# A change to a kernel

A Trainium2 kernel in raw Bass. Each change is traced through the code before it is run; then its result is given, and at the end why.

## The inputs

From the reference program:

~~~python
kernel_name = 'mk_decoder_postln_d4_seqx_r8_2b7f1e'
~~~

The reference program's inputs, by name, type and shape:

~~~text
x: float32 [8, 56, 256]
ctx_512: float32 [8, 1500, 64]
L0_attn_Wq: float32 [256, 2048]
L0_attn_Wk: float32 [256, 1024]
L0_attn_Wv: float32 [256, 1024]
L0_attn_Wg: float32 [256, 8]
L0_attn_Wc: float32 [2048, 256]
L0_attn_bc: float32 [256]
L0_xattn_Wq: float32 [2048, 256]
L0_xattn_w_kc_q: float32 [16, 128, 192]
L0_xattn_w_kc_kv: float32 [16, 128, 64]
L0_xattn_W_qr: float32 [16, 192, 64]
L0_xattn_W_kr: float32 [16, 64, 64]
L0_xattn_Wo: float32 [256, 2048]
L0_ffn_w_router: float32 [256, 128]
L0_ffn_w_gate: float32 [256, 1024]
L0_ffn_w_up: float32 [256, 1024]
L0_ffn_w_down: float32 [128, 256]
L0_ffn_amplitudes: float32 [128, 8, 2]
L0_ffn_expert_scale: float32 [128]
L0_ffn_shared_w_gate: float32 [256, 256]
L0_ffn_shared_w_up: float32 [256, 256]
L0_ffn_shared_w_down: float32 [256, 256]
L1_attn_q_weight: float32 [256, 256]
L1_attn_k_weight: float32 [256, 256]
L1_attn_v_weight: float32 [256, 256]
L1_attn_o_weight: float32 [256, 256]
L1_attn_q_bias: float32 [256]
L1_attn_k_bias: float32 [256]
L1_attn_v_bias: float32 [256]
L1_attn_o_bias: float32 [256]
L1_xattn_Wq: float32 [256, 256]
L1_xattn_Wkv_expand: float32 [512, 64]
L1_xattn_Wout: float32 [256, 256]
L1_ffn_router_w: float32 [16, 256]
L1_ffn_router_bias: float32 [16]
L1_ffn_Wu: float32 [16, 256, 128]
L1_ffn_Wg: float32 [16, 256, 128]
L1_ffn_Wd: float32 [16, 128, 256]
L1_ffn_Su: float32 [1, 256, 256]
L1_ffn_Sg: float32 [1, 256, 256]
L1_ffn_Sd: float32 [1, 256, 256]
L2_attn_q_w: float32 [256, 256]
L2_attn_kv_w: float32 [128, 256]
L2_attn_c_w: float32 [256, 256]
L2_xattn_Wq: float32 [2048, 256]
L2_xattn_w_kc_q: float32 [16, 128, 192]
L2_xattn_w_kc_kv: float32 [16, 128, 64]
L2_xattn_W_qr: float32 [16, 192, 64]
L2_xattn_W_kr: float32 [16, 64, 64]
L2_xattn_Wo: float32 [256, 2048]
L2_ffn_gate_w: float32 [8, 256]
L2_ffn_w_gate: float32 [8, 128, 256]
L2_ffn_w_up: float32 [8, 128, 256]
L2_ffn_w_down: float32 [8, 256, 128]
L2_ffn_sh_gate: float32 [256, 256]
L2_ffn_sh_up: float32 [256, 256]
L2_ffn_sh_down: float32 [256, 256]
L2_ffn_se_gate_w: float32 [1, 256]
L3_attn_norm_w: float32 [256]
L3_attn_wq: float32 [2048, 256]
L3_attn_wk: float32 [2048, 256]
L3_attn_wv: float32 [2048, 256]
L3_attn_wo: float32 [256, 2048]
L3_attn_qA: float32 [16, 256]
L3_attn_qB: float32 [2048, 16]
L3_attn_kA: float32 [16, 256]
L3_attn_kB: float32 [2048, 16]
L3_attn_vA: float32 [16, 256]
L3_attn_vB: float32 [2048, 16]
L3_attn_oA: float32 [16, 2048]
L3_attn_oB: float32 [256, 16]
L3_xattn_Wq: float32 [2048, 256]
L3_xattn_w_kc_q: float32 [16, 128, 192]
L3_xattn_w_kc_kv: float32 [16, 128, 64]
L3_xattn_W_qr: float32 [16, 192, 64]
L3_xattn_W_kr: float32 [16, 64, 64]
L3_xattn_Wo: float32 [256, 2048]
L3_ffn_router_w: float32 [8, 256]
L3_ffn_wg: float32 [8, 256, 176]
L3_ffn_wu: float32 [8, 256, 176]
L3_ffn_wd: float32 [8, 176, 256]
L3_ffn_sg: float32 [256, 352]
L3_ffn_su: float32 [256, 352]
L3_ffn_sd: float32 [352, 256]
~~~

## The kernel

This version passes the check below. Parts that the changes do not touch are left out, as marked.

~~~python
import concourse.bass as bass
from concourse import mybir
from contextlib import ExitStack
F32 = mybir.dt.float32
ALU = mybir.AluOpType
ACT = mybir.ActivationFunctionType
AX = mybir.AxisListType
B, T, D = 8, 56, 256
TP = 64
NT = B * T
J = B // 2
KT = D // 128
# ... lines 13 to 17 left out
        self.handle = handle
        self.base = 0
        self.n = 0
    def next(self):
        self.n += 1
        return self.handle, 1
    def at(self, k):
        return self.base + k
    def last(self):
        return self.base + self.n
class Core:
# ... lines 29 to 49 left out
        self.ps = ctx.enter_context(nc.psum_tensor("ps", [128, 8, 512], F32))
        self.loaded = {}
        self.shared, self.taken = [], 0
    def at(self, off, n, parts=128):
        assert off + n <= ARENA, (off, n)
        return self.arena[0:parts, off:off + n]
    def sem(self, name):
        return Sem(self.ctx.enter_context(self.nc.semaphore(name)))
    def stage_sem(self):
        if self.taken == len(self.shared):
            self.shared.append(self.sem("stage_%d" % self.taken))
        self.taken += 1
        sem = self.shared[self.taken - 1]
        sem.base, sem.n = sem.base + sem.n, 0
        return sem
    def load(self, eng, group, items):
        if group not in self.loaded:
            self.loaded[group] = self.sem("load_" + group)
# ... lines 68 to 86 left out
                halves = [(dst[n], self.dram[name][n]) for n in (slice(0, 112), slice(112, LP))]
            for to, src in halves:
                eng.dma_start(to, src).then_inc(self.loaded[group].handle, 16)
                self.loaded[group].n += 16
class Stage:
    def __init__(self, c, name):
        self.c, self.name = c, name
        c.taken = 0
        self.copied_dve, self.copied_act = c.stage_sem(), c.stage_sem()
        self.dve_chain = c.stage_sem()
        self.act_chain = c.stage_sem()
        self.y_done = c.stage_sem()
        self.var_ready = c.stage_sem()
        self.std_ready = c.stage_sem()
        self.factored = c.stage_sem()
        self.normed_dve = c.stage_sem()
# ... lines 103 to 112 stand in the diff
        if self.copied_dve.base:
            eng.wait_ge(self.copied_dve.handle, self.copied_dve.base)
            eng.wait_ge(self.copied_act.handle, self.copied_act.base)
def keep_busy(c, bank, n, rhs=None, cols=512):
    rhs = c.ctx_feat[:, 0, :] if rhs is None else rhs
    for _ in range(n):
        c.nc.tensor.matmul(c.ps[:, bank, 0:cols], c.ident[:], rhs[:, 0:cols], start=True, stop=True, skip_group_check=True)
def y_of(c, s, j):
    bank, half = s.y[j]
    return c.ps[:, bank, half * D:(half + 1) * D]
def next_residual(c, j):
    bank, half = Y_BANKS[j]
    c.nc.tensor.matmul(c.ps[:, bank, half * D:(half + 1) * D], c.ident[:], c.x_tok[:, j, :], start=half == 0, stop=False,
                       skip_group_check=True)
Y_BANKS = [(0, 0), (0, 1), (1, 0), (1, 1)]
def residual(c, s, js=range(J)):
    for j in js:
        c.nc.tensor.matmul(y_of(c, s, j), c.ident[:], c.x_tok[:, j, :], start=s.y[j][1] == 0, stop=False,
                           skip_group_check=True)
def norm_statistics(c, s, dve, js):
    for j in js:
        dve.wait_ge(s.y_done.handle, s.y_done.at(1 + max(i for i in range(J) if s.y[i][0] == s.y[j][0])))
        if s.summed:
            c.nc.vector.bn_stats(c.stats[:, j, :], y_of(c, s, j)).then_inc(*s.dve_chain.next())
        else:
            c.nc.vector.tensor_tensor(c.x_tok[:, j, :], y_of(c, s, j), c.x_tok[:, j, :], ALU.add).then_inc(*s.dve_chain.next())
            dve.wait_ge(s.dve_chain.handle, s.dve_chain.last())
            c.nc.vector.bn_stats(c.stats[:, j, :], c.x_tok[:, j, :]).then_inc(*s.dve_chain.next())
    dve.wait_ge(s.dve_chain.handle, s.dve_chain.last())
    for j in js:
        c.nc.vector.bn_aggr(c.mv[:, j, :], c.stats[:, j, :]).then_inc(*s.var_ready.next())
def norm_factors(c, s, dve, js):
    a, b = js[0], js[-1] + 1
    dve.wait_ge(s.var_ready.handle, s.var_ready.at(b))
    dve.wait_ge(s.std_ready.handle, s.std_ready.at(s.groups.index(js) + 1))
    c.nc.vector.reciprocal(c.rstd[:, a:b], c.std[:, a:b]).then_inc(*s.dve_chain.next())
    dve.wait_ge(s.dve_chain.handle, s.dve_chain.last())
    if any(j in s.by_act for j in js):
        c.nc.vector.scalar_tensor_tensor(out=c.shift[:, a:b], in0=c.mv[:, a:b, 0], scalar=-1.0, in1=c.rstd[:, a:b],
                                         op0=ALU.mult, op1=ALU.mult).then_inc(*s.factored.next())
def norm_apply(c, s, j):
    c.nc.vector.tensor_scalar(s.dest[:, j, :], y_of(c, s, j) if s.summed else c.x_tok[:, j, :], c.mv[:, j, 0:1],
                              c.rstd[:, j:j + 1], ALU.subtract, ALU.mult).then_inc(*s.normed_dve.next())
def turned(c, s, j):
    return c.ps[:, s.turn_at[j], 0:D].rearrange("p (k b t) -> p k b t", k=KT, b=2)
def norm_vector(c, s, dve, last, groups=None):
    if s.stats_first:
        for js in s.groups:
            norm_statistics(c, s, dve, js)
    for js in s.groups if groups is None else groups:
        if not s.stats_first:
            norm_statistics(c, s, dve, js)
        norm_factors(c, s, dve, js)
        for j in js:
            if j not in s.by_act:
                norm_apply(c, s, j)
    if groups is None and not last:
# ... lines 170 to 176 stand in the diff
                for k in range(KT):
                    c.nc.vector.tensor_scalar(c.x_feat[:, k, 2 * j:2 * j + 2, :], turned(c, s, j)[:, k], s.rms[:, k:k + 1], None,
                                              ALU.mult).then_inc(*s.copied_dve.next())
                continue
            c.nc.vector.tensor_copy(c.x_feat[:, :, 2 * j:2 * j + 2, :], turned(c, s, j)).then_inc(*s.copied_dve.next())
def norm_scalar(c, s, act, last):
    c.nc.scalar.activation(c.warm[:], c.eps[:], ACT.Sqrt).then_inc(*s.act_chain.next())
    if s.stats_first:
        for js in s.groups:
            a, b = js[0], js[-1] + 1
            act.wait_ge(s.var_ready.handle, s.var_ready.at(b))
            c.nc.scalar.activation(c.std[:, a:b], c.mv[:, a:b, 1], ACT.Sqrt, bias=c.eps[:]).then_inc(*s.std_ready.next())
    for n, js in enumerate(s.groups):
        a, b = js[0], js[-1] + 1
        act.wait_ge(s.var_ready.handle, s.var_ready.at(b))
        if s.stats_first:
            pass
        elif s.rms is None:
            c.nc.scalar.activation(c.std[:, a:b], c.mv[:, a:b, 1], ACT.Sqrt, bias=c.eps[:]).then_inc(*s.std_ready.next())
        else:
            c.nc.scalar.activation(c.std[:, a:b], c.mv[:, a:b, 1], ACT.Sqrt, bias=c.eps2[:, 0:1], scale=1.0 + 1e-6).then_inc(*s.std_ready.next())
            c.nc.scalar.activation(c.std2[:, a:b], c.mv[:, a:b, 1], ACT.Sqrt, bias=c.eps2[:, 1:2], scale=0.25).then_inc(*s.act_chain.next())
        mine = [j for j in js if j in s.by_act]
        if mine:
            act.wait_ge(s.factored.handle, s.factored.at(n + 1))
        for j in mine:
            c.nc.scalar.activation(s.dest[:, j, :], y_of(c, s, j) if s.summed else c.x_tok[:, j, :], ACT.Identity,
                                   bias=c.shift[:, j:j + 1], scale=c.rstd[:, j:j + 1]).then_inc(*s.normed_act.next())
    act.wait_ge(s.std_ready.handle, s.std_ready.last())
# ... lines 206 to 212 stand in the diff
            for k in range(KT):
                c.nc.scalar.activation(c.x_feat[:, k, 2 * j:2 * j + 2, :], turned(c, s, j)[:, k], ACT.Copy,
                                       scale=s.rms[:, k:k + 1]).then_inc(*s.copied_act.next())
            continue
        c.nc.scalar.copy(c.x_feat[:, :, 2 * j:2 * j + 2, :], turned(c, s, j)).then_inc(*s.copied_act.next())
def norm_turn(c, s, pe, j):
    done, mates = (s.normed_act, s.by_act) if j in s.by_act else (s.normed_dve, [i for i in range(J) if i not in s.by_act])
    pe.wait_ge(done.handle, done.at(mates.index(j) + 1))
    for k in range(KT):
        t = c.nc.tensor.transpose(c.ps[:, s.turn_at[j], k * 128:(k + 1) * 128], s.dest[:, j, k * 128:(k + 1) * 128], c.ident[:])
# ... lines 223 to 228 stand in the diff
    keep_busy(c, s.idle_bank, 1, None, 256)
    for j in s.order:
        norm_turn(c, s, pe, j)
    if s.ahead:
        for j in range(J):
            next_residual(c, j)
    else:
        keep_busy(c, s.idle_bank, 1, None, 256)
def norm_store(c, s, sp, out):
    rows = out.rearrange("(j h) t d -> h t j d", h=2)
    sp.wait_ge(s.normed_dve.handle, s.normed_dve.at(J - len(s.by_act)))
    sp.wait_ge(s.normed_act.handle, s.normed_act.at(len(s.by_act)))
    stored = s.sem("stored")
    for h in range(2):
        sp.dma_start(rows[h], c.x_tok[h * TP:h * TP + T, :, :]).then_inc(stored.handle, 16)
    sp.wait_ge(stored.handle, stored.at(32))
def valid(ap):
    return ap.rearrange("p (b t) -> p b t", b=B)
# ... lines 247 to 263 left out
def l0_attention(c, prefetch):
# ... lines 265 to 279 left out
    gate = c.at(30464, 1792)
# ... lines 281 to 293 left out
    rotated = s.sem("rotated")
    projected = s.sem("projected")
    out_act = s.sem("copied_act")
    out_dve = s.sem("copied_dve")
    padded, biased = s.sem("padded"), s.sem("biased")
    gates_in, lg_exp, lg_in, lg_ln, masked_in = (s.sem(x) for x in ("gates", "lg_exp", "lg_in", "lg_ln", "masked"))
    diffs, gate_exp, gate_in = s.sem("diffs"), s.sem("gate_exp"), s.sem("gate_in")
    scored, squared, a_in, summed, rs_in, diag_in, spread_mm, rn_in, weighed, y_in, projected_y = (
        s.sem(x) for x in ("scored", "squared", "a_in", "summed", "rs_in", "diag_in", "spread_mm", "rn_in",
# ... lines 303 to 312 left out
    def copy_out(n):
        kind, i = banks[n]
        bank = c.ps[:, 2 + n % 6, :]
        if kind == "k":
            return kT[:, i, :, 0:T], valid(bank[:, 0:NT])
        if kind == "q":
            return qT[:, i, :, :], valid(bank[:, 0:NT])
# ... lines 320 to 358 left out
    def _(pe):
# ... lines 360 to 367 left out
        for n, (kind, i) in enumerate(banks):
# ... lines 369 to 372 left out
            if kind == "context":
                if i == 3:
                    keep_busy(c, 0, 3, wq[:, 0, :])
# ... lines 376 to 391 left out
            if n in GATES_AT:
                i = GATES_AT.index(n)
# ... lines 394 to 460 left out
    def _(act):
# ... lines 462 to 468 left out
        for n in range(1, NB, 2):
            act.wait_ge(projected.handle, projected.at(n + 1))
            nc.scalar.copy(*copy_out(n)).then_inc(*out_act.next())
            if n in GATES_AT:
                i = GATES_AT.index(n)
                act.wait_ge(diffs.handle, diffs.at(i + 1))
                for e in range(2):
                    nc.scalar.activation(gate[:, (2 * i + e) * 448:(2 * i + e + 1) * 448], c.ps[:, e, 0:448],
# ... lines 477 to 493 left out
    def _(dve):
# ... lines 495 to 517 left out
        for n in range(0, NB, 2):
            dve.wait_ge(projected.handle, projected.at(n + 1))
            nc.vector.tensor_copy(*copy_out(n)).then_inc(*out_dve.next())
            if n in ROTATE_AT:
                j = ROTATE_AT.index(n)
# ... lines 523 to 538 left out
        g3 = gate.rearrange("p (a t) -> p a t", t=T)
        nc.vector.tensor_tensor(g3, g3, causal.unsqueeze(1).broadcast_to([128, GH * J, T]), ALU.mult).then_inc(*s.dve_chain.next())
        dve.wait_ge(s.dve_chain.handle, s.dve_chain.last())
        g4 = gate.rearrange("p (g j o t) -> p g j o t", g=GH, j=J, o=1)
# ... lines 543 to 593 left out
def cross_attention(c, name, o, rope, now, prefetch):
    nc, s = c.nc, Stage(c, name)
    s.summed, s.groups, s.by_act = False, [range(0, 3), range(3, 4)], [0, 1]
    s.y, s.turn_at, s.idle_bank, s.order = [(0, 0), (0, 1), (1, 0), (4, 0)], (2, 3, 5, 7), 6, range(J)
# ... lines 598 to 629 left out
    wide_mm, wide_in = [s.sem("wide_mm_%d" % r) for r in range(2)], s.sem("wide_in")
    kz_mm, kz_in, fold_mm, fold_in = s.sem("kz_mm"), s.sem("kz_in"), s.sem("fold_mm"), s.sem("fold_in")
    hk_mm, hk_in, lat_mm, lat_in, wide_act = (s.sem(x) for x in ("hk_mm", "hk_in", "lat_mm", "lat_in", "wide_act"))
    big2_mm, big3_mm, prod2_in, prod3_in, rot2_in, rot3_in = (
        s.sem(x) for x in ("big2_mm", "big3_mm", "prod2_in", "prod3_in", "rot2_in", "rot3_in"))
    scored, lowered, exped, recip, normed = (
        [s.sem(x + "_%d" % e) for e in range(2)] for x in ("scored", "lowered", "exped", "recip", "normed"))
    maxed, turned_lo, turned_hi, d_in, a_in, pv_mm, kept, ct_in, ct_last = (
        s.sem(x) for x in ("maxed", "turned_lo", "turned_hi", "d_in", "a_in", "pv_mm", "kept", "ct_in", "ct_last"))
    cm_mm, padded = s.sem("cm_mm"), s.sem("padded")
    cm_act, cm_dve = s.sem("cm_act"), s.sem("cm_dve")
# ... lines 641 to 671 left out
    def _(sp):
# ... lines 673 to 675 left out
        if not rope:
            sp.wait_ge(wide_in.handle, wide_in.at(4))
# ... lines 678 to 701 left out
    def _(pe):
# ... lines 703 to 706 left out
        def wide(g):
            for i in range(4):
                for e in range(2):
                    for r in range(2):
# ... lines 711 to 714 left out
                        if i == 3 and e == 1:
                            m.then_inc(*wide_mm[r].next())
# ... lines 717 to 725 left out
        def first(h):
# ... lines 727 to 732 left out
        def second(p):
# ... lines 734 to 739 left out
            if p == 0:
                pe.wait_ge(wide_in.handle, wide_in.at(8))
# ... lines 742 to 752 left out
        def third(p):
            pe.wait_ge(wide_in.handle, wide_in.at(4 * (p // 4) + 4))
# ... lines 755 to 764 left out
        def fold_kz(g):
            pe.wait_ge(wide_in.handle, wide_in.at(2 * (g // 2) + 2))
# ... lines 767 to 783 left out
        def folded(p):
            pe.wait_ge(fold_in.handle, fold_in.at(p // 2 + 1))
            if p < 2:
                pe.wait_ge(wide_in.handle, wide_in.at(4))
# ... lines 788 to 793 left out
        def score(i, k):
# ... lines 795 to 805 left out
            for e in range(2):
# ... lines 807 to 811 left out
                elif k == score_order(i)[-1]:
                    m.then_inc(*scored[1].next())
        if rope:
            first(0)
            wide(0)
            first(1)
            pe.wait_ge(wide_in.handle, wide_in.at(4))
            pe.wait_ge(wide_act.handle, wide_act.at(4))
            wide(1)
            for p in range(NH // 2):
                if p == 4:
                    arrived("_next")
                second(p)
                if p < NH // 2 - 1:
                    first(2 * p + 2)
                if p > 0:
                    third(p - 1)
                if p < NH // 2 - 1:
                    first(2 * p + 3)
# ... lines 831 to 841 left out
        else:
            for t in range(8):
                if t < 2:
                    wide(t)
                if t == 1:
                    keep_busy(c, 4, 1, None, 256)
                if 1 <= t <= 4:
                    fold_kz(t - 1)
                if t == 1:
                    keep_busy(c, 4, 1)
                if t == 2:
                    arrived("_next")
                    keep_busy(c, 5, 1)
                if t == 3:
                    keep_busy(c, 5, 1, None, 256)
# ... lines 857 to 918 left out
        for i in range(1, NU):
            for k in range(3):
                score(i, k)
            if i == 1:
                pe.wait_ge(cm_act.handle, cm_act.at(3))
                keep_busy(c, 6, 1)
                keep_busy(c, 6, 1, None, 256)
# ... lines 926 to 937 left out
        for j in range(3):
            norm_turn(c, s, pe, j)
# ... lines 940 to 942 left out
        pe.wait_ge(s.var_ready.handle, s.var_ready.at(J))
        keep_busy(c, s.idle_bank, 1, None, 256)
        norm_turn(c, s, pe, 3)
        next_residual(c, 3)
    @block.scalar
    def _(act):
        s.begin(act)
        nc.scalar.activation(c.warm[:], c.eps[:], ACT.Exp).then_inc(*s.act_chain.next())
        def place(p):
            act.wait_ge(lat_mm.handle, lat_mm.at(p + 1))
            for r in range(2):
                for e in range(2):
                    nc.scalar.copy(q2[e * 64:(e + 1) * 64, :, (2 * p + r + 8 * e) % NH, :],
                                   valid(c.ps[r * 64:(r + 1) * 64, 6 + p % 2, 0:NT])[:, e::2, :]).then_inc(*lat_in.next())
        if rope:
            for h in range(NH):
# ... lines 959 to 962 left out
                if h < 2:
                    act.wait_ge(wide_mm[1].handle, wide_mm[1].at(h + 1))
# ... lines 965 to 987 left out
        def exp(i, e):
            act.wait_ge(lowered[e].handle, lowered[e].at(i + 1))
            if i == 0 and not rope:
                act.wait_ge(wide_in.handle, wide_in.at(4))
# ... lines 992 to 994 left out
        def copy_turned(i, k, r):
            done = turned_hi if r else turned_lo
            act.wait_ge(done.handle, done.at(3 * i + turn_order(i).index(k) + 1))
# ... lines 998 to 1013 left out
    def _(dve):
        s.begin(dve)
        def wide_out(g):
            for r in range(2):
                dve.wait_ge(wide_mm[r].handle, wide_mm[r].at(g + 1))
                nc.vector.tensor_copy(zr[:, g, r], c.ps[0:DH, wide_bank(g, r), :].rearrange("p (i n) -> p i n", i=4)).then_inc(*wide_in.next())
# ... lines 1020 to 1023 left out
        if rope:
            for g in range(2):
                dve.wait_ge(wide_mm[0].handle, wide_mm[0].at(g + 1))
                dve.wait_ge(padded.handle, padded.at(1))
                for to, frm in z_parts(g, 0):
                    nc.vector.tensor_copy(to, frm).then_inc(*wide_in.next())
            for p in range(NH // 2):
# ... lines 1031 to 1042 left out
                big3 = valid(c.ps[:, big3_bank(p), 0:NT])
# ... lines 1044 to 1110 left out
        norm_vector(c, s, dve, False, s.groups[:1])
        keep_last(NU - 1)
        dve.wait_ge(ct_last.handle, ct_last.last())
        norm_vector(c, s, dve, False, s.groups[1:])
        norm_out(c, s, dve)
class Experts:
    def __init__(self, cols, experts, top, chunks, gate_tiles, gate, up, down, downs, router, extra, width, tiles):
        self.cols, self.experts, self.top, self.chunks = cols, experts, top, chunks
        self.hidden, self.gate, self.up, self.down, self.downs = gate_tiles, gate, up, down, downs
        self.router, self.extra, self.width, self.tiles = router, extra, width, tiles
def feed_forward(c, name, f, now, prefetch, store=None, meanwhile=None):
    nc, s = c.nc, Stage(c, name)
    kind, E, last = name[:2], f.experts, store is not None
    mixing = kind == "L0"
    wg = c.at(f.gate, KT * f.hidden).rearrange("p (k n) -> p k n", k=KT)
    wu = c.at(f.up, KT * f.hidden).rearrange("p (k n) -> p k n", k=KT)
# ... lines 1127 to 1134 stand in the diff
    R = (experts + 3) // 4
    combT = c.at(W + 1920, NT)
    wideT = [c.at(W + (1920 + 448 * r if r < 2 else 3680 + 448 * r), NT) for r in range(R)]
    if mixing:
        wideT = wideT[1:] + [c.at(W + 4576, NT)]
        comb = c.at(22256, 512).rearrange("p (j e) -> p j e", j=J)
        mixed = c.at(22000, 256).rearrange("p (r m) -> p r m", r=R)
    else:
        comb = c.at(22000, J * R * 128).rearrange("p (j r m) -> p j r m", j=J, r=R)
    tiles = [c.at(at, NT) for at in f.tiles]
    cand = c.at(W + 2880, J * (E + 8)).rearrange("p (j e) -> p j e", j=J)
    left = c.at(W + 3424, J * (E + 8)).rearrange("p (j e) -> p j e", j=J)
    ex = c.at(W + 3968, J * E).rearrange("p (j e) -> p j e", j=J)
    top8 = c.at(W + 4480, J * 8).rearrange("p (j e) -> p j e", j=J)
    small = c.at(W + 4512, 32)
    mix = c.at(W + 4544, 32)
    logits, expin, exped, comb_in, comb_t, combT_in = (
# ... lines 1152 to 1158 stand in the diff
    def of_chunk(n):
        k = f.chunks[n][2]
        a, b = (min((128 * k + p) // f.width, experts - 1) for p in (0, 127))
        return [(b, 128)] + ([(a, f.width * (a + 1) - 128 * k)] if a != b else [])
    def bank(n):
        return 2 + 3 * (n % 2)
    block = c.block
    @block.sync
    def _(sp):
        s.begin(sp)
        if now:
            c.load(sp, name + "_late", now)
        prefetch(sp)
        if last:
            norm_store(c, s, sp, store)
    @block.gpsimd
    def _(pool):
# ... lines 1176 to 1178 left out
        nc.gpsimd.memset(mixed if mixing else comb, 0.0).then_inc(*padded.next())
        nc.gpsimd.memset(cand[:, :, E:E + 8], -3.0e38).then_inc(*padded.next())
        pool.wait_ge(padded.handle, padded.at(4))
        for i, n in enumerate(weighted):
            if i >= len(tiles):
                pool.wait_ge(hid_in.handle, hid_in.at(weighted[i - len(tiles)] + 1))
            tile = tiles[i % len(tiles)]
            for step, (e, rows) in enumerate(of_chunk(n)):
                pool.wait_ge(wide_in.handle, wide_in.at(e // 4 + 1))
# ... lines 1188 to 1190 left out
                nc.gpsimd.partition_broadcast(tile[0:rows], wideT[e // 4][row:row + 1], channels=rows).then_inc(
                    *(bc_in if step + 1 == len(of_chunk(n)) else bc_half).next())
    @block.tensor
    def _(pe):
# ... lines 1195 to 1197 left out
            for k in range(KT):
                m = nc.tensor.matmul(c.ps[:, 7, j * f.cols:(j + 1) * f.cols], c.x_feat[:, k, 2 * j:2 * j + 2, :],
                                     wr[:, k, :], start=(k == 0), stop=(k == KT - 1))
        m.then_inc(*logits.next())
        def arrived_late():
            if now:
                pe.wait_ge(c.loaded[name + "_late"].handle, 16 * c.expect[name + "_late"])
        def gate_up(n):
            if n - 1 > 0:
                if n - 2 in weighted:
                    pe.wait_ge(prod_in.handle, prod_in.at(weighted.index(n - 2) + 1))
                else:
                    pe.wait_ge(hid_in.handle, hid_in.at(n - 1))
            m_ = f.chunks[n][0]
            for i, w in enumerate((wg, wu)):
# ... lines 1213 to 1218 stand in the diff
                pe.wait_ge(wide_in.handle, wide_in.at(r - 1))
            bank = c.ps[:, 7 - 3 * (r % 2), :]
            if mixing:
                m = nc.tensor.matmul(bank[:, 0:NT], mixed[:, r, :], combT, start=True, stop=True)
            else:
# ... lines 1224 to 1233 stand in the diff
        gate_up(0)
        gate_up(1)
        if mixing:
            down(0)
            gate_up(2)
            down(1)
        pe.wait_ge(comb_in.handle, comb_in.at(1))
        if mixing:
            for j in range(J):
                t = nc.tensor.transpose(c.ps[:, 7, j * 128:(j + 1) * 128], comb[:, j, :], c.ident[:])
            t.then_inc(*comb_t.next())
            gate_up(3)
            pe.wait_ge(combT_in.handle, combT_in.at(1))
        widen(0)
        widen(1)
# ... lines 1249 to 1260 stand in the diff
        s.begin(act)
        act.wait_ge(expin.handle, expin.at(1))
        nc.scalar.activation(ex, ex, ACT.Exp).then_inc(*exped.next())
        act.wait_ge(exped.handle, exped.last())
        if f.cols > E:
            act.wait_ge(expin.handle, expin.at(2))
            nc.scalar.activation(small[:, 24:28].rearrange("p (j o) -> p j o", j=J),
                                      c.ps[:, 7, 0:J * f.cols].rearrange("p (j e) -> p j e", j=J)[:, :, E:E + 1],
                                      ACT.Exp, scale=-1.0).then_inc(*exped.next())
# ... lines 1270 to 1276 stand in the diff
            act.wait_ge(silu_in.handle, silu_in.last())
        norm_scalar(c, s, act, last)
    @block.vector
    def _(dve):
        s.begin(dve)
        V = nc.vector
        dve.wait_ge(c.loaded[name].handle, 16 * c.expect[name])
        dve.wait_ge(padded.handle, padded.at(4))
        spr = lambda ap: ap.unsqueeze(2).broadcast_to([128, J, E])
        if mixing:
            amp = c.at(f.extra, 16)
            scale = c.at(f.extra + 16, 1)
            V.tensor_tensor(amp, amp, amp, ALU.mult).then_inc(*s.dve_chain.next())
            dve.wait_ge(s.dve_chain.handle, s.dve_chain.last())
            V.tensor_reduce(mix[:, 0:8], amp.rearrange("p (k two) -> p k two", two=2), AX.X, ALU.add).then_inc(*s.dve_chain.next())
# ... lines 1292 to 1297 left out
            dve.wait_ge(s.dve_chain.handle, s.dve_chain.last())
            V.tensor_scalar(mix[:, 0:8], mix[:, 0:8], mix[:, 8:9], scale, ALU.mult, ALU.mult).then_inc(*s.dve_chain.next())
            dve.wait_ge(s.dve_chain.handle, s.dve_chain.last())
            V.tensor_copy(mixed.rearrange("p r (g m) -> p r g m", g=4)[:, :, :, 0],
                          mix[:, 0:8].rearrange("p (r g) -> p r g", r=R)).then_inc(*s.dve_chain.next())
            dve.wait_ge(s.dve_chain.handle, s.dve_chain.last())
        def product(n):
            m_ = f.chunks[n][0]
            dve.wait_ge(silu_in.handle, silu_in.at(n + 1))
            sl = silu[n % 2][0:m_]
            V.tensor_tensor(sl, c.ps[0:m_, bank(n) + 1, 0:NT], sl, ALU.mult).then_inc(*prod_in.next())
        def gated(n):
            m_ = f.chunks[n][0]
            dve.wait_ge(silu_in.handle, silu_in.at(n + 1))
            if n - 1 > 0:
                dve.wait_ge(down_mm.handle, down_mm.at(n - 1))
# ... lines 1314 to 1320 stand in the diff
                dve.wait_ge(prod_in.handle, prod_in.at(i + 1))
                dve.wait_ge(bc_in.handle, bc_in.at(i + 1))
                V.tensor_tensor(h, valid(tiles[i % len(tiles)][0:m_]), valid(sl), ALU.mult).then_inc(*hid_in.next())
            else:
                V.tensor_tensor(h, valid(up), valid(sl), ALU.mult).then_inc(*hid_in.next())
            if meanwhile is not None and n >= 2:
                meanwhile(s, dve, n - 2)
        dve.wait_ge(logits.handle, logits.at(1))
        lg = c.ps[:, 7, 0:J * f.cols].rearrange("p (j e) -> p j e", j=J)[:, :, 0:E]
        V.tensor_reduce(small[:, 0:4], lg, AX.X, ALU.max).then_inc(*s.dve_chain.next())
        dve.wait_ge(s.dve_chain.handle, s.dve_chain.last())
        V.tensor_tensor(ex, lg, spr(small[:, 0:4]), ALU.subtract).then_inc(*expin.next())
        dve.wait_ge(expin.handle, expin.last())
        if kind == "L1":
            bias = c.at(f.extra, 16)
            V.tensor_tensor(cand[:, :, 0:E], lg, bias.unsqueeze(1).broadcast_to([128, J, E]), ALU.add).then_inc(*s.dve_chain.next())
            dve.wait_ge(s.dve_chain.handle, s.dve_chain.last())
        elif not mixing:
# ... lines 1339 to 1341 left out
        if mixing:
# ... lines 1343 to 1348 left out
        if mixing:
# ... lines 1350 to 1357 left out
        if mixing:
# ... lines 1359 to 1362 left out
        V.tensor_tensor(ex, cand[:, :, 0:E] if mixing else ex, left[:, :, 0:E], ALU.mult).then_inc(*s.dve_chain.next())
# ... lines 1364 to 1378 left out
        if mixing:
# ... lines 1380 to 1386 left out
        if mixing:
# ... lines 1388 to 1391 left out
        def wide_out(r):
            dve.wait_ge(wide_mm.handle, wide_mm.at(r + 1))
            bank = c.ps[:, 7 - 3 * (r % 2), :]
            V.tensor_copy(valid(wideT[r]), valid(bank[:, 0:NT]) if mixing else
                          bank.rearrange("p (b t) -> p b t", b=B)[:, :, 0:T]).then_inc(*wide_in.next())
        if 0 in weighted:
            product(0)
            wide_out(0)
        for n in range(2 if mixing else 0, N):
            if mixing and n == 2:
# ... lines 1402 to 1404 left out
            if n == 0 and n not in weighted:
                wide_out(0)
            if not mixing and n + 1 < R:
                wide_out(n + 1)
        norm_vector(c, s, dve, last)
class SmallHeads:
    def __init__(self, c, s, base, hd, scale, mask, v_at=None, residual_in=None, part_at=None, k_at=None):
        self.residual_in, self.compact, self.after_first = residual_in, None, None
        s.y, s.turn_at, s.idle_bank = [(2, 0), (2, 1), (3, 0), (4, 0)], (0, 1, 5, 7), 6
        s.groups, s.stats_first = [range(0, 3), range(3, 4)], True
# ... lines 1415 to 1435 left out
        self.freed, self.halved, self.eighths, self.reduced = (s.sem(x) for x in ("freed", "halved", "eighths", "reduced"))
        (self.scored, self.shifted, self.exped, self.turned, self.t_act, self.ctx_mm, self.summed, self.ctx_in,
         self.ctx_t, self.ctxT_in, self.padded, self.q_in, self.k_in, self.v_in) = (s.sem(i) for i in range(14))
# ... lines 1439 to 1460 left out
    def tensor(self, pe, q_steps, k_steps, v_steps):
# ... lines 1462 to 1467 left out
        def scores(g):
            if g == 1:
                keep_busy(c, 6, 2 if self.mask is None else 1)
                pe.wait_ge(self.shifted.handle, self.shifted.at(1))
            k, m_ = divmod(2 * g, self.nm)
# ... lines 1473 to 1480 left out
            elif g > 0:
                pe.wait_ge(freed.handle, freed.at(last))
            for b in range(B):
                for i in range(4):
                    m = nc.tensor.matmul(
                        c.ps[(b % 2) * TP:(b % 2 + 1) * TP, 2 + i, 0:NT]
                        .rearrange("p (e j t) -> p e j t", e=2, t=T)[:, :, b // 2, :],
                        self.q[32 * i:32 * i + 32, k, b, :], self.k[32 * i:32 * i + 32, m_:m_ + 2, k, b, 0:T],
# ... lines 1489 to 1500 left out
        def context(g):
            if g == 0 and v_steps > 0:
                pe.wait_ge(self.v_in.handle, self.v_in.at(v_steps))
            for i in range(4):
                pe.wait_ge(self.t_act.handle, self.t_act.at(4 * g + i + 1))
                for e in range(2):
                    k, m_ = divmod(2 * g + e, self.nm)
                    f = k * 128 + 32 * i + m_ * self.hd
# ... lines 1509 to 1534 left out
        keep_busy(c, 5, 1, None, 256)
    def vector(self, dve):
        c, s, V = self.c, self.s, self.c.nc.vector
# ... lines 1538 to 1586 left out
    def scalar(self, act):
# ... lines 1588 to 1598 left out
        for k in range(KT):
            act.wait_ge(self.ctx_t.handle, self.ctx_t.at(k + 1))
            turned = c.ps[:, 6 + k, :].rearrange("p (b t) -> p b t", b=B)
            if self.compact is not None:
                A.copy(valid(self.compact[:, k * NT:(k + 1) * NT]), turned[:, :, 0:T]).then_inc(*self.ctxT_in.next())
# ... lines 1604 to 1612 left out
CH, CL = NT // 32, 32
# ... lines 1614 to 1617 left out
def quantise(c, s, dve, tm_in, tmax_in, source, src, res, cb, small, cb_in, done):
    V = c.nc.vector
    r3 = res.rearrange("p (n l) -> p n l", l=CL)
    s3 = src.rearrange("p (n l) -> p n l", l=CL)
    N = KT * CH
    f = lambda i: small[:, i * N:(i + 1) * N]
    mx, mn, cmax, sc, inv = (f(i) for i in range(5))
    small_at = 8 * N
# ... lines 1626 to 1631 left out
    spread = lambda ap: ap.unsqueeze(2).broadcast_to([128, N, CL])
    for k in range(KT):
        at = slice(k * CH, (k + 1) * CH)
# ... lines 1635 to 1647 left out
    V.tensor_tensor(tm, cmax[:, 0:CH], cmax[:, CH:N], ALU.max).then_inc(*tm_in.next())
# ... lines 1649 to 1660 left out
    V.scalar_tensor_tensor(out=by_k(sc), in0=by_k(sc), scalar=2.0, in1=thr[:, :, 0].unsqueeze(1).broadcast_to([128, KT, CH]),
                           op0=ALU.mult, op1=ALU.max).then_inc(*s.dve_chain.next())
# ... lines 1663 to 1678 left out
def quantise_weights(c, s, dve, step):
    V = c.nc.vector
# ... lines 1681 to 1688 left out
    elif step == 1:
# ... lines 1690 to 1692 left out
    elif step == 2:
        V.tensor_tensor(wq4, w, wsc[:, 8:16].unsqueeze(2).broadcast_to([128, 8, D]), ALU.mult).then_inc(*s.dve_chain.next())
    elif step == 3:
        V.tensor_scalar(wq4, wq4, MAGIC, MAGIC, ALU.add, ALU.subtract).then_inc(*s.dve_chain.next())
    elif step == 4:
        V.tensor_scalar(wq4, wq4, 7.0, -8.0, ALU.min, ALU.max).then_inc(*s.dve_chain.next())
    elif step == 5:
        V.tensor_tensor(wq4, wq4, wsc[:, 0:8].unsqueeze(2).broadcast_to([128, 8, D]), ALU.mult).then_inc(*s.dve_chain.next())
    dve.wait_ge(s.dve_chain.handle, s.dve_chain.last())
def l1_attention(c, now, prefetch):
# ... lines 1703 to 1706 left out
    W = 15700
    wq4 = c.at(WQ4_AT, 2048).rearrange("p (w n) -> p w n", n=D)
    wqT = c.at(W + 2048, 2048).rearrange("p (w k n) -> p w k n", w=4, k=KT)
    W += 4096
    SRC_AT = W
    src, res, cbx = (c.at(W + i * 2 * NT, 2 * NT) for i in range(3))
    W += 6 * NT
    small = c.at(W, 320)
    cb = c.at(W + 320, 28)
    W += 376
    vT = c.at(W, 1024).rearrange("p (k b t) -> p k b t", k=KT, b=B)
    W += 1024
    biased = s.sem("biased")
    at = SmallHeads(c, s, W, 8, 8 ** -0.5, None, None, biased, part_at=SRC_AT)
    at.compact = src
    resP = at.p.rearrange("p i e t -> p (i e t)")[:, 0:1024].rearrange("p (k b t) -> p k b t", k=KT, b=B)
    cbP = at.p.rearrange("p i e t -> p (i e t)")[:, 1024:2048].rearrange("p (k b t) -> p k b t", k=KT, b=B)
    tm_in, tmax_in, cb_in, cbx_in, cbp_in, quant, wt_mm, wt_in, proj, got, vt_in, v_mm, resp_in = (
        s.sem(x) for x in ("tm_in", "tmax_in", "cb_in", "cbx_in", "cbp_in", "quant", "wt_mm", "wt_in", "proj", "got", "vt_in", "v_mm",
                           "resp_in"))
    x_mm, x_in = s.sem("x_mm"), s.sem("x_in")
# ... lines 1728 to 1768 left out
    def _(pe):
# ... lines 1770 to 1778 left out
        for k in range(KT):
            pe.wait_ge(cbx_in.handle, cbx_in.at(k + 1))
            for n in range(6):
                w_, m_ = (1, 0, 2)[n // 2], n % 2
                nc.tensor.matmul(c.ps[:, 2 + n, 0:NT], wT[:, w_, k, m_ * 128:(m_ + 1) * 128],
                                 cbx[:, k * NT:(k + 1) * NT], start=(k == 0), stop=False, skip_group_check=True)
        pe.wait_ge(quant.handle, quant.at(1))
        for n in range(6):
            w_, m_ = (1, 0, 2)[n // 2], n % 2
            for k in range(KT):
                m = nc.tensor.matmul(c.ps[:, 2 + n, 0:NT], wqT[:, w_, k, m_ * 128:(m_ + 1) * 128],
# ... lines 1790 to 1795 left out
        at.after_first = values
        at.tensor(pe, 2, 2 * at.nm, 4)
        pe.wait_ge(c.loaded["L1_xattn"].handle, 16 * c.expect["L1_xattn"])
        for m_ in range(2):
            m = nc.tensor.matmul(c.ps[:, m_, 0:NT], x_wkv[:, m_ * 128:(m_ + 1) * 128], x_lat[:, :, 0:T], start=True, stop=True)
# ... lines 1801 to 1805 left out
        keep_busy(c, 5, 1, None, 256)
# ... lines 1807 to 1812 left out
        keep_busy(c, 5, 4)
# ... lines 1814 to 1820 left out
    def _(act):
# ... lines 1822 to 1828 left out
        for k in range(KT):
            act.wait_ge(proj.handle, proj.at(2 + k + 1))
            nc.scalar.activation(at.q[:, k, :, 0:T], valid(c.ps[:, 4 + k, 0:NT]), ACT.Identity,
# ... lines 1832 to 1850 left out
        for k in range(KT):
            act.wait_ge(x_mm.handle, x_mm.at(k + 1))
            for m in range(2):
                nc.scalar.activation(x_k[:, m, k, :, 0:T], valid(c.ps[:, k, 0:NT]), ACT.Copy,
# ... lines 1855 to 1862 left out
    def _(dve):
        s.begin(dve)
        V = nc.vector
        dve.wait_ge(c.loaded["L1_attn"].handle, 16 * c.expect["L1_attn"])
        def from_x(k):
            V.tensor_copy(valid(src[:, k * NT:(k + 1) * NT]), c.x_feat[:, k, :, 0:T]).then_inc(*s.dve_chain.next())
# ... lines 1869 to 1873 left out
        for k in range(KT):
            dve.wait_ge(proj.handle, proj.at(k + 1))
            for m in range(at.nm):
                V.tensor_scalar(at.k[:, m, k, :, 0:T], valid(c.ps[:, 2 + k, 0:NT]), bias[:, 2 + k:3 + k],
# ... lines 1878 to 1892 left out
def l1_cross(c, now, prefetch):
# ... lines 1894 to 1897 left out
    at = SmallHeads(c, s, 15360, 16, 0.25, mask, 0, k_at=L1X_K_AT)
    s.turn_at, s.idle_bank, s.ahead = (5, 6, 7, 2), 1, True
    proj = s.sem("proj")
# ... lines 1901 to 1912 left out
    def _(pe):
        s.begin(pe)
        pe.wait_ge(c.loaded["L1_xattn"].handle, 16 * c.expect["L1_xattn"])
        for m_ in range(2):
            for k in range(KT):
                m = nc.tensor.matmul(c.ps[:, 2 + m_, 0:NT], wq[:, k, m_ * 128:(m_ + 1) * 128],
# ... lines 1919 to 1924 left out
    def _(act):
# ... lines 1926 to 1928 left out
        for k in range(KT):
            act.wait_ge(proj.handle, proj.at(k + 1))
            nc.scalar.copy(at.q[:, k, :, 0:T], valid(c.ps[:, 2 + k, 0:NT])).then_inc(*at.q_in.next())
# ... lines 1932 to 1942 left out
def l2_attention(c, now, prefetch):
# ... lines 1944 to 1948 left out
    at = SmallHeads(c, s, 16384, 16, 0.25, mask)
    prod = [c.at(at.end + i * NT, NT) for i in range(2)]
    turned_k = [c.at(at.end + (2 + i) * NT, NT) for i in range(2)]
    proj, rotated = s.sem("proj"), s.sem("rotated")
# ... lines 1953 to 1964 left out
    def _(pe):
        s.begin(pe)
        pe.wait_ge(c.loaded["L2_attn"].handle, 16 * c.expect["L2_attn"])
        for n in range(8):
            w_, m_ = (1 - n // 4) * 2 + n % 2, n // 2 % 2
            for k in range(KT):
                m = nc.tensor.matmul(c.ps[:, n, 0:NT], w[:, w_, k, m_ * 128:(m_ + 1) * 128],
# ... lines 1972 to 1980 left out
        at.after_first = lambda: values(1)
# ... lines 1982 to 1985 left out
    def _(act):
# ... lines 1987 to 1989 left out
        for k in range(KT):
            act.wait_ge(rotated.handle, rotated.at(k + 1))
            for m in range(at.nm):
                nc.scalar.activation(at.k[:, m, k, :, 0:T], valid(turned_k[k]), ACT.Copy,
# ... lines 1994 to 2002 left out
    def _(dve):
        s.begin(dve)
        V = nc.vector
        dve.wait_ge(c.loaded["L2_attn"].handle, 16 * c.expect["L2_attn"])
        for n in range(4):
            dve.wait_ge(proj.handle, proj.at(2 * n + 2))
            for i in range(2):
                V.tensor_tensor(valid(prod[i]), valid(c.ps[:, 2 * n + i, 0:NT]),
# ... lines 2011 to 2015 left out
            else:
                V.tensor_tensor(at.q[:, n - 2, :, 0:T], valid(prod[0]), valid(prod[1]), ALU.add).then_inc(*at.q_in.next())
# ... lines 2018 to 2026 left out
def l3_attention(c, now, prefetch):
# ... lines 2028 to 2035 left out
    W = 16384
    hf = c.x_feat
    q = [c.at(W + 2048 + 512 * i, 512).rearrange("p (b t) -> p b t", b=B) for i in range(2)]
    kk = [c.at(W + 3072 + NT * i, NT).rearrange("p (b t) -> p b t", b=B) for i in range(2)]
    prod = [c.at(W + 3968 + NT * i, NT) for i in range(4)]
    p = [c.at(W + 5760 + 256 * i, 256).rearrange("p (j t) -> p j t", j=J) for i in range(2)]
    pT = [c.at(W + 6272 + 256 * i, 256).rearrange("p (g q) -> p g q", g=2) for i in range(2)]
    small = c.at(W + 6784, 64)
    yT = [c.at(35400 + 512 * i, 512).rearrange("p (b t) -> p b t", b=B) for i in range(2)]
    padded = s.sem("padded")
    doubled = s.sem("doubled")
    lora_in, v_mm, v_act = (s.sem(x) for x in ("lora_in", "v_mm", "v_act"))
    lora_mm = [s.sem("lora_mm_%d" % i) for i in range(4)]
    swapped, turned_in = (s.sem(x) for x in ("swapped", "turned_in"))
    q_mm, k_mm, prod_in, qk_in, scored, shifted, exped, p_in, turned, pt_in, y_mm, y_in, out_mm = (
        s.sem(x) for x in ("q_mm", "k_mm", "prod_in", "qk_in", "scored", "shifted", "exped", "p_in", "turned",
# ... lines 2052 to 2058 left out
    def folded(i, r):
        return lora_in.at(folds.index((i, r)) + 1)
# ... lines 2061 to 2076 left out
    def _(pool):
# ... lines 2078 to 2083 left out
        for n in range(2 * NH):
# ... lines 2085 to 2087 left out
            nc.gpsimd.tensor_tensor(valid(b), valid(b), tab[:, 1, :].unsqueeze(1).broadcast_to([128, B, T]),
                                    ALU.mult).then_inc(*turned_in.next())
            pool.wait_ge(prod_in.handle, prod_in.at(n + 1))
# ... lines 2091 to 2094 left out
            nc.gpsimd.tensor_tensor(dst, valid(a), valid(b), ALU.subtract).then_inc(*qk_in.next())
    @block.tensor
    def _(pe):
# ... lines 2098 to 2124 left out
        keep_busy(c, 6, 1, None, 256)
# ... lines 2126 to 2141 left out
        def qk(h):
            for i, (weights, done) in enumerate(((wq, q_mm), (wk, k_mm))):
                if h > 0:
                    pe.wait_ge(prod_in.handle, prod_in.at(2 * h - 1 + i))
# ... lines 2146 to 2235 left out
    def _(dve):
        s.begin(dve)
        V = nc.vector
# ... lines 2239 to 2253 left out
        def rotate(n):
# ... lines 2255 to 2258 left out
            V.tensor_tensor(valid(prod[2 * i]), valid(c.ps[:, 2 + i, 0:NT]),
                            tab[:, 0, :].unsqueeze(1).broadcast_to([128, B, T]), ALU.mult).then_inc(*prod_in.next())
# ... lines 2261 to 2299 left out
def ffn_loads(c, name, f):
    tag = name[:2] + "f"
    d = {"gate": (tag + "_gate", c.at(f.gate, KT * f.hidden)), "up": (tag + "_up", c.at(f.up, KT * f.hidden)),
         "down": (tag + "_down", c.at(f.down, f.downs * D)), "router": (tag + "_router", c.at(f.router, KT * f.cols))}
# ... lines 2304 to 2308 left out
def decoder_program(nc, dram, out):
    with ExitStack() as ctx:
# ... lines 2311 to 2319 left out
        nothing = lambda sp: None
# ... lines 2321 to 2326 left out
        def stage_l0_ffn():
            def ahead(sp):
                c.load(sp, "L1_attn", L1_ATTN_LOADS(c))
                c.load(sp, "L1_xattn", L1_X_LOADS(c))
                c.load(sp, "L1_ffn", pick(fl["L1_ffn"], "gate", "up"))
            feed_forward(c, "L0_ffn", spec["L0_ffn"], [], ahead, None, lambda s, dve, step: quantise_weights(c, s, dve, step))
        def stage_l1_attn():
            l1_attention(c, [], nothing)
        def stage_l1_x():
            l1_cross(c, [], lambda sp: c.load(sp, "L1_ffn", pick(
                fl["L1_ffn"], "down", "router", "extra")))
        def stage_l1_ffn():
            feed_forward(c, "L1_ffn", spec["L1_ffn"], [], lambda sp: c.load(sp, "L2_attn", L2_ATTN_LOADS(c)))
        def stage_l2_attn():
            def ahead(sp):
# ... lines 2342 to 2344 left out
            l2_attention(c, [], ahead)
        def stage_l2_x():
            cross_attention(c, "L2_xattn", X_AT, True, [], lambda sp: c.load(sp, "L2_ffn", pick(
                fl["L2_ffn"], "gate", "up", "down", "router")))
# ... lines 2349 to 2353 left out
        def stage_l3_x():
            cross_attention(c, "L3_xattn", X3_AT, False, [("L3_xattn_next", pick(x3, "Wq")), ("L3_xattn_last", pick(x3, "kckv", "Wo"))],
                            lambda sp: c.load(sp, "L3_ffn", pick(fl["L3_ffn"], "router", "gate", "up")))
        def stage_l3_ffn():
            feed_forward(c, "L3_ffn", spec["L3_ffn"], pick(fl["L3_ffn"], "down"), nothing, out)
# ... lines 2359 to 2362 left out
def lay_out(i, np):
    f = lambda n: np.asarray(i[n])
    out = {}
    def tiles(w):
# ... lines 2367 to 2393 left out
    out["L0a_Wq"], out["L0a_Wk"], out["L0a_Wv"] = tiles(f("L0_attn_Wq")), tiles(f("L0_attn_Wk")), tiles(f("L0_attn_Wv"))
    out["L0a_Wg"], out["L0a_Wc"] = tiles(f("L0_attn_Wg")), tiles(f("L0_attn_Wc"))
# ... lines 2396 to 2404 left out
    for l in "023":
        g = lambda n: f(f"L{l}_xattn_{n}")
        t = f"L{l}x_"
        if l == "3":
            out[t + "Wq"] = tiles(g("Wq"))
            out[t + "kcqT"] = np.ascontiguousarray(g("w_kc_q").transpose(2, 0, 1).reshape(2, DH, -1).transpose(1, 0, 2).reshape(DH, -1))
        else:
            out[t + "Wq"] = tiles(g("Wq").T)
# ... lines 2413 to 2416 left out
        out[t + "Wo"] = tiles(g("Wo").T)
    cat = lambda parts: tiles(np.concatenate(parts, axis=1))
    out["L0f_gate"] = cat([f("L0_ffn_shared_w_gate"), f("L0_ffn_w_gate")])
    out["L0f_up"] = cat([f("L0_ffn_shared_w_up"), f("L0_ffn_w_up")])
    out["L0f_down"] = tiles(np.concatenate([f("L0_ffn_shared_w_down"), f("L0_ffn_w_down")], 0))
    out["L0f_router"] = tiles(f("L0_ffn_w_router"))
# ... lines 2423 to 2426 left out
    out["L1f_down"] = tiles(np.concatenate([f("L1_ffn_Sd")[0], f("L1_ffn_Wd").reshape(-1, D)], 0))
    out["L1f_router"] = tiles(f("L1_ffn_router_w").T)
# ... lines 2429 to 2434 left out
    out["L2f_down"] = tiles(np.concatenate([f("L2_ffn_w_down").transpose(0, 2, 1).reshape(-1, D), f("L2_ffn_sh_down").T], 0))
    out["L2f_router"] = tiles(np.concatenate([f("L2_ffn_gate_w"), f("L2_ffn_se_gate_w")], 0).T)
# ... lines 2437 to 2440 left out
    out["L3f_down"] = tiles(np.concatenate([f("L3_ffn_sd"), np.zeros((32, D), np.float32),
                                            f("L3_ffn_wd").reshape(-1, D)], 0))
    out["L3f_router"] = tiles(f("L3_ffn_router_w").T)
    out["L3f_spread"] = spread(8, 1408, 176)
    ws = [f(f"L1_attn_{n}_weight") for n in "qkvo"]
    out["L1a_W"] = np.concatenate([tiles(w) for w in ws], 1)
    out["L1a_WT"] = np.concatenate([tiles(w.T) for w in ws], 1)
# ... lines 2448 to 2450 left out
    out["L1x_Wq"], out["L1x_Wout"] = tiles(f("L1_xattn_Wq").T), tiles(f("L1_xattn_Wout").T)
# ... lines 2452 to 2459 left out
    out["L2a_W"] = np.concatenate([tiles(w.T) for w in (qw, swap(qw), kw, swap(kw), vw)], 1)
    out["L2a_Wo"] = tiles(f("L2_attn_c_w").T)
# ... lines 2462 to 2465 left out
    out["L3a_wq"], out["L3a_wk"], out["L3a_wv"] = (tiles(f(f"L3_attn_w{n}").T) for n in "qkv")
    out["L3a_wo"] = tiles(f("L3_attn_wo").T)
# ... lines 2468 to 2495 left out
~~~

## The check

Each version is built for the chip and then run in the instruction-level simulator with its race detector on. The run must end, and the outputs must be finite and agree with the reference within bounds. A version can fail by a data race, a semaphore race, a deadlock, NaN or inf, wrong values, a read of memory that it has not written, or a refusal by the build. The simulator fills memory that was never written with NaN and refuses most reads of bytes that still belong to an earlier tile.

## Change 1, to the kernel above

~~~diff
--- before.py
+++ after.py
@@ -103,10 +103,10 @@
         self.normed_act = c.stage_sem()
         self.x_turned = c.stage_sem()
         self.summed, self.groups, self.by_act = True, [range(J)], [0, 1]
-        self.order = (0, 2, 1, 3)
+        self.order, self.placed_by_act = (0, 2, 1, 3), [0, 1]
         self.rms, self.rms_ready, self.dest = None, None, c.x_tok
         self.y, self.turn_at, self.idle_bank = Y_BANKS, (2, 3, 5, 6), 7
-        self.ahead, self.stats_first = False, False
+        self.ahead, self.stats_first, self.by_bank = False, False, False
     def sem(self, what):
         return self.c.stage_sem()
     def begin(self, eng):
@@ -170,7 +170,7 @@
         norm_out(c, s, dve)
 def norm_out(c, s, dve):
     for j in range(J):
-        if j not in s.by_act:
+        if j not in s.placed_by_act:
             dve.wait_ge(s.x_turned.handle, s.x_turned.at(s.order.index(j) + 1))
             if s.rms is not None:
                 dve.wait_ge(c.loaded["L3_small"].handle, 16 * 3)
@@ -206,7 +206,7 @@
     if last:
         return
     act.wait_ge(s.act_chain.handle, s.act_chain.last())
-    for j in s.by_act:
+    for j in s.placed_by_act:
         act.wait_ge(s.x_turned.handle, s.x_turned.at(s.order.index(j) + 1))
         if s.rms is not None:
             act.wait_ge(c.loaded["L3_small"].handle, 16 * 3)
@@ -223,6 +223,17 @@
     t.then_inc(*s.x_turned.next())
 def norm_tensor(c, s, pe, last):
     if last:
+        return
+    if s.by_bank:
+        keep_busy(c, s.idle_bank, 1)
+        for j in s.groups[0]:
+            norm_turn(c, s, pe, j)
+        keep_busy(c, s.idle_bank, 1, None, 256)
+        pe.wait_ge(s.var_ready.handle, s.var_ready.at(J))
+        keep_busy(c, s.idle_bank, 1, None, 256)
+        for j in s.groups[1]:
+            norm_turn(c, s, pe, j)
+        keep_busy(c, s.idle_bank, 1, None, 256)
         return
     keep_busy(c, s.idle_bank, 1 if s.stats_first else 2)
     pe.wait_ge(s.var_ready.handle, s.var_ready.at(J))
@@ -1127,8 +1138,10 @@
     wd = c.at(f.down, f.downs * D).rearrange("p (h n) -> p h n", n=D)
     wr = c.at(f.router, KT * f.cols).rearrange("p (k n) -> p k n", k=KT)
     W = 16384
+    s.groups, s.by_act, s.order, s.by_bank = [range(0, 2), range(2, 4)], [0, 1], range(J), True
+    s.placed_by_act = [0, 1, 2]
     if kind == "L2":
-        s.rms, s.dest = c.at(23900, 2), c.at(W, 1024).rearrange("p (j n) -> p j n", j=J)
+        s.rms, s.dest = c.at(23900, 2), c.at(f.gate, 1024).rearrange("p (j n) -> p j n", j=J)
     hid = [c.at(W + 512 * i, 512).rearrange("p (b t) -> p b t", b=B) for i in range(2)]
     silu = [c.at(W + 1024 + NT * i, NT) for i in range(2)]
     experts = 8 if mixing else f.cols if kind == "L2" else E
@@ -1152,7 +1165,7 @@
         s.sem(x) for x in ("logits", "expin", "exped", "comb_in", "comb_t", "combT_in"))
     gu_mm, bc_half, bc_in, silu_in, hid_in, down_mm, padded = (
         s.sem(x) for x in ("gu_mm", "bc_half", "bc_in", "silu_in", "hid_in", "down_mm", "padded"))
-    wide_in, wide_mm, prod_in = s.sem("wide_in"), s.sem("wide_mm"), s.sem("prod_in")
+    wide_in, wide_mm, prod_in, gate_mm = (s.sem(x) for x in ("wide_in", "wide_mm", "prod_in", "gate_mm"))
     N = len(f.chunks)
     depth = 3 if kind in ("L0", "L2") else 2
     weighted = [n for n, ch in enumerate(f.chunks) if ch[2] is not None]
@@ -1213,6 +1226,8 @@
                 for k in range(KT):
                     m = nc.tensor.matmul(c.ps[0:m_, bank(n) + i, 0:NT], w[:, k, n * 128:n * 128 + m_],
                                          c.x_feat[:, k, :, 0:T], start=(k == 0), stop=(k == KT - 1))
+                if n == N - 1 and i == 0:
+                    m.then_inc(*gate_mm.next())
             m.then_inc(*gu_mm.next())
         def widen(r):
             if r >= 2:
@@ -1224,10 +1239,10 @@
                 for j in range(J):
                     m = nc.tensor.transpose(bank[:, j * 128:(j + 1) * 128], comb[:, j, r, :], c.ident[:])
             m.then_inc(*wide_mm.next())
-        def down(n):
+        def down(n, js=range(J)):
             pe.wait_ge(hid_in.handle, hid_in.at(n + 1))
             m_, t = f.chunks[n][0], f.chunks[n][1]
-            for j in range(J):
+            for j in js:
                 m = project_out(c, s, j, hid[n % 2][0:m_, 2 * j:2 * j + 2, :], wd[0:m_, t, :], n == N - 1)
             if n < N - 1:
                 m.then_inc(*down_mm.next())
@@ -1249,12 +1264,15 @@
         arrived_late()
         if depth == 3:
             gate_up(4 if mixing else 2)
-        for n in range(2 if mixing else 0, N):
+        for n in range(2 if mixing else 0, N - 2):
             down(n)
             if 2 <= n + 2 < R:
                 widen(n + 2)
             if n + depth < N:
                 gate_up(n + depth)
+        for js in s.groups:
+            down(N - 2, js)
+            down(N - 1, js)
         norm_tensor(c, s, pe, last)
     @block.scalar
     def _(act):
@@ -1270,7 +1288,10 @@
             act.wait_ge(exped.handle, exped.last())
         for n in range(N):
             m_ = f.chunks[n][0]
-            act.wait_ge(gu_mm.handle, gu_mm.at(n + 1))
+            if n == N - 1:
+                act.wait_ge(gate_mm.handle, gate_mm.at(1))
+            else:
+                act.wait_ge(gu_mm.handle, gu_mm.at(n + 1))
             if n - 1 > 0:
                 act.wait_ge(hid_in.handle, hid_in.at(n - 1))
             nc.scalar.activation(silu[n % 2][0:m_], c.ps[0:m_, bank(n), 0:NT], ACT.Silu).then_inc(*silu_in.next())
@@ -1314,7 +1335,14 @@
             up = c.ps[0:m_, bank(n) + 1, 0:NT]
             h = hid[n % 2][0:m_, :, 0:T]
             sl = silu[n % 2][0:m_]
-            if n in weighted:
+            if n == N - 1:
+                i = weighted.index(n)
+                dve.wait_ge(bc_in.handle, bc_in.at(i + 1))
+                V.tensor_tensor(sl, tiles[i % len(tiles)][0:m_], sl, ALU.mult).then_inc(*prod_in.next())
+                dve.wait_ge(prod_in.handle, prod_in.at(i + 1))
+                dve.wait_ge(gu_mm.handle, gu_mm.at(n + 1))
+                V.tensor_tensor(h, valid(up), valid(sl), ALU.mult).then_inc(*hid_in.next())
+            elif n in weighted:
                 i = weighted.index(n)
                 if n > 0:
                     product(n)
~~~

### Trace

1. The hunks in order.
- `Stage.__init__`: adds `placed_by_act = [0, 1]` and `by_bank = False`.
- `norm_out`, `norm_scalar`: the copies from `turned` into `x_feat` are split by `placed_by_act` instead of `by_act`.
- `norm_tensor`: a `by_bank` branch transposes group 0, waits for `var_ready.at(J)`, then transposes group 1.
- `feed_forward` head: groups `[0,1]` and `[2,3]`, order 0..3, `placed_by_act = [0, 1, 2]`; the L2 `s.dest` moves from `W` to `f.gate`.
- A new semaphore `gate_mm`, raised after the gate matmuls of chunk N-1.
- `down` takes `js`; the main loop ends at N-3; a tail runs `down(N-2, js)`, `down(N-1, js)` per group.
- ScalarE: the last Silu waits on `gate_mm`.
- VectorE `gated(N-1)`: multiplies `sl` by the tile first, then waits on `gu_mm`, then multiplies by `up`.

2. Defaults. Other stages get `placed_by_act = [0, 1]`. `cross_attention` prints `by_act = [0, 1]`, equal to it. Lines of other stages that could set `by_act` are left out. The split still covers every j once.

3. PE tail and `down_mm`. The tail is `down(N-2,{0,1})`, `down(N-1,{0,1})`, `down(N-2,{2,3})`, `down(N-1,{2,3})`. The line `if n < N - 1: m.then_inc(*down_mm.next())` fires twice for N-2, so `down_mm` ends at N instead of N-1. The waits are `down_mm.at(n - 1)` for n up to N-1, so at most `at(N-2)`, which is the increment of `down(N-3)`. All increments come from PE matmuls, which complete in program order according to the Trainium skill, "TensorE: Matmul & The Clock Gate". `stage_sem` sets `base = base + n`, so the extra count carries into the next stage. No wait is ambiguous.

4. Does the shorter loop drop work? Iterations N-2 and N-1 had `gate_up(n + depth)` with n + depth ≥ N, so none. `widen(n + 2)` needs n + 2 < R, with R at most a few against N chunks; `meanwhile` steps up to 5 imply N ≥ 8 for L0, and a hidden width of 1408 gives 11 weighted chunks for L3. Nothing is lost. `hid[(N-2)%2]` and `hid[(N-1)%2]` are distinct, and neither is rewritten after `gated(N-1)`.

5. `y_done`. `project_out` is left out. `norm_statistics` waits on `y_done.at(1 + max(i ...))`: 2 for bank 0 and 4 for bank 1. The calls with `n == N - 1` true still come in order j = 0, 1, 2, 3. Count 2 now arrives before the bank 1 writes, and VectorE then reads bank 0 only. Different banks do not collide.

6. Last chunk, ScalarE. The Silu reads `bank(n)` after `gate_mm.at(1)` while PE writes `bank(n) + 1`, a separate bank. The gate matmul carries one increment, since `gu_mm` goes on the up matmul. The wait `hid_in.at(n - 1)` for the `silu` buffer stays.

7. Last chunk, VectorE. `weighted.index(N-1)` requires the last chunk to be weighted. The layouts put shared weights first for L0, L1 and L3. For L2, `experts = f.cols` includes the shared-gate column, which makes its chunks weighted by the printed code; the chunk table itself is left out. The in-place product has both inputs in SBUF from partition 0 with shape [m_, 448]. It is the (i+1)-th increment of `prod_in`, matching `prod_in.at(i + 1)`. `gu_mm.at(N)` covers the read of `up`. `silu_in.at(N)` covers `sl`, and `bc_in.at(i+1)` covers the tile. The old branch read the same tile bytes through `valid`. Only the multiplication order differs.

8. Norm, bank 0. VectorE: `bn_stats` for j = 0, 1, `bn_aggr` raises `var_ready` to 2, reciprocal after `std_ready.at(1)`, shift raises `factored` to 1. ScalarE waits on `factored.at(1)` and reads bank 0. VectorE's bank 0 reads precede `dve_chain.last()` and the chain up to `factored`. VectorE then works on bank 1 only. ScalarE never reads bank 1 because `mine` is empty for group 1. No two engines share a bank.

9. Group 1 statistics against ScalarE. ScalarE reads `shift[:,0:2]` and `rstd[:,0:2]`; VectorE writes `mv[:,2:4]` and `rstd[:,2:4]`; these are disjoint. `std[:,2:4]` follows `var_ready.at(4)`. Does a cycle form? ScalarE group 1 needs `var_ready` 4, which needs `y_done` 4 from PE, and that is issued before any PE norm wait. PE `norm_turn(0)` needs `normed_act.at(1)`, which needs only group 0. No cycle exists.

10. The first `keep_busy` writes bank 7. The old code also issued it before any wait, after `down(N-1)` and its `hid_in.at(N)` wait; VectorE's bank 7 reads precede `gated(N-1)` through waited chains. The new branch keeps that position.

11. Transposes into banks 2 and 3 (j = 0, 1) now come before `var_ready.at(J)`. Banks 2 and 3 are gate and up banks of even chunks. Their last readers are the Silu and `gated` of N-1 or N-2, ordered by `hid_in.at(N)`, which PE waits on in `down(N-1)`; `gated` waits on `silu_in` first. Banks 5 and 6 are covered the same way.

12. `x_turned` counts. With order 0..3, `s.order.index(j) + 1` is j + 1, and PE turns 0, 1, 2, 3. `mates.index` gives `normed_act` 1, 2 and `normed_dve` 1, 2. ScalarE copies banks 2, 3, 5; VectorE copies bank 6 after count 4. ScalarE's copy of bank 5 may overlap the PE write of bank 6, a different bank. `x_feat` readers (gate/up matmuls) finish before the transposes that raise `x_turned`. `copied_act` totals 3 and `copied_dve` 1 (6 and 2 for L2); the printed `begin` waits on `.base`, which follows the counts, and `copied_dve.base` stays non-zero.

13. L2 `dest`. At `W` it aliased `hid`, which group 1's down matmuls still read when ScalarE writes group 0; the move to `f.gate` avoids that. Readers of `wg` are PE matmuls, the last being gate N-1, which completes before `y_done` 2, upstream of `factored`. Could a prefetch land on `f.gate`? The L2 prefetch lines are left out; `wg` is read until the stage's last chunk, so a load there would break the passing version. The L3 `gate` load is issued in the later `L3_xattn` stage. The transposes of `dest` precede `x_turned`, the copies and `begin`. Later readers of `std2` are left out.

14. `x_tok` as `dest` in L0, L1, L3. ScalarE writes j = 0, 1 after `y_done` 2; the residual matmuls that read `x_tok` were issued earlier on PE. `norm_store` waits on `normed_dve.at(2)` and `normed_act.at(2)`, both reached. `s.ahead` is false in `feed_forward` as printed, so skipping `next_residual` changes nothing.

15. `gate_mm` takes one more shared slot in `feed_forward`, and the growth is at most one semaphore.

16. Weighing. No printed line yields a certain fault. The riskiest new accesses are ScalarE's write of `dest` at `f.gate`, closed by `factored.at(1)` behind `y_done.at(2)`, and the early transposes into banks 2 and 3, closed by `hid_in.at(N)`. The forecast is that the version passes.

Verdict before the run: it passes the check (chance of passing: 80 in 100).

### Result

The version passed the check. It also gave the right result on a Trainium2 chip.

## Why change 1 passed

A near version failed with a data race:

~~~text
PsumBankConflict: PSUM bank conflict (core 0): DVE READ(ps) and the earlier Activation READ(ps) both use PSUM bank 0, partitions 0-31, and nothing orders them: the earlier instruction is Activation instruction #307 and engine DVE is only synchronized with Activation instructions through #306.
Prior Instruction I-5648 : ACT Activation wait:S[stage_7]>=3 out=[dt.float32@x_tok_set:[[1024, 128], [1, 256]]] in=[dt.float32@ps_set:[[4096, 128], [1, 256]], dt.float32@shift_set:[[4, 128], [1, 1]], dt.float32@rstd_set:[[4, 128], [1, 1]], 0] func=ActivationFunctionType.Identity  update:S[stage_9]++1
[cut]
~~~

From that version to this one (the hunks that bear on the fault; 4 others are left out):

~~~diff
--- before.py
+++ after.py
@@ -157,15 +157,4 @@
     return c.ps[:, s.turn_at[j], 0:D].rearrange("p (k b t) -> p k b t", k=KT, b=2)
 def norm_vector(c, s, dve, last, groups=None):
-    if s.by_bank:
-        first, second = s.groups
-        norm_statistics(c, s, dve, first)
-        norm_factors(c, s, dve, first)
-        norm_statistics(c, s, dve, second)
-        norm_apply(c, s, first[1])
-        norm_factors(c, s, dve, second)
-        norm_apply(c, s, second[1])
-        if not last:
-            norm_out(c, s, dve)
-        return
     if s.stats_first:
         for js in s.groups:
@@ -1151,7 +1139,8 @@
     wr = c.at(f.router, KT * f.cols).rearrange("p (k n) -> p k n", k=KT)
     W = 16384
-    s.groups, s.by_act, s.order, s.by_bank = [range(0, 2), range(2, 4)], [0, 2], range(J), True
+    s.groups, s.by_act, s.order, s.by_bank = [range(0, 2), range(2, 4)], [0, 1], range(J), True
+    s.placed_by_act = [0, 1, 2]
     if kind == "L2":
-        s.rms, s.dest = c.at(23900, 2), c.at(W, 1024).rearrange("p (j n) -> p j n", j=J)
+        s.rms, s.dest = c.at(23900, 2), c.at(f.gate, 1024).rearrange("p (j n) -> p j n", j=J)
     hid = [c.at(W + 512 * i, 512).rearrange("p (b t) -> p b t", b=B) for i in range(2)]
     silu = [c.at(W + 1024 + NT * i, NT) for i in range(2)]
~~~

Each `y` bank in `feed_forward` holds two token tiles: `Y_BANKS = [(0, 0), (0, 1), (1, 0), (1, 1)]`. Once the norm is split into groups, the easiest break is ScalarE and VectorE reading one bank together. The line `s.groups, s.by_act, s.order, s.by_bank = [range(0, 2), range(2, 4)], [0, 1], range(J), True` gives bank 0 (j = 0, 1) to ScalarE and bank 1 (j = 2, 3) to VectorE. ScalarE's reads follow `act.wait_ge(s.factored.handle, s.factored.at(n + 1))`, which comes after VectorE's `bn_stats` reads of bank 0. After that VectorE reads only bank 1 for the norm.

The near version had `by_act = [0, 2]`. ScalarE's Identity read j = 0, columns 0 to 255 of bank 0, which fits I-5648 (the message prints the bank and the width 256, not the column offset): func Identity, out `x_tok`, in `ps`, `shift`, `rstd`. VectorE's `norm_apply(c, s, first[1])` read j = 1, columns 256 to 511 of the same bank, and is the only VectorE read of bank 0 after `factored` in the printed norm, so it is the DVE read that the message leaves unnamed. It has no wait on `normed_act`.

The rule comes from the Trainium skill, "PSUM — Partial Sum Buffer", and the message agrees: two engines on one bank and quadrant collide, even read against read on disjoint columns, and the reads can return wrong data. The chip run of this version gave the right result.

The trace in hindsight. The forecast was right. Step 8 decided it: bank 0 goes to ScalarE behind `factored.at(1)`, and VectorE's norm reads stay on bank 1. Step 16 ranked the `f.gate` write and the early transposes as riskiest, not this bank split. Step 4 inferred N from `meanwhile` and the width 1408. Steps 2, 5, 7, 13 and 14 rested on left-out lines: other stages' `by_act`, `project_out`, the chunk table, the L2 prefetch and the residual matmuls. Step 15 left the semaphore count open. The pass settles that the last chunk is weighted, the semaphores fit, and the detector saw no race at `f.gate`.

To carry over. When a change reassigns PSUM tiles between ScalarE and VectorE, map each tile to its bank and check that two tiles of one bank are read by one engine, or that a semaphore orders the two readers.
